# A change to a kernel

A Trainium2 kernel in raw Bass. Each change is traced through the code before it is run; then its result is given, and at the end why.

## The inputs

The reference program's inputs, by name, type and shape:

~~~text
L0_attn_inputs: float32 [8, 512, 128]
L0_attn_wq0: float32 [128, 128]
L0_attn_wq1: float32 [128, 128]
L0_attn_wk0: float32 [128, 128]
L0_attn_wk1: float32 [128, 128]
L0_attn_wv: float32 [128, 128]
L0_attn_wo: float32 [128, 128]
L0_attn_l0: float32 [8]
L0_attn_l1: float32 [8]
L0_attn_l2: float32 [8]
L0_attn_l3: float32 [8]
L0_attn_ln_w: float32 [16, 8]
L0_attn_ln_b: float32 [16, 8]
L0_ffn_gate_w: float32 [128, 4]
L0_ffn_gate_b: float32 [4]
L0_ffn_sw1: float32 [2, 128, 512]
L0_ffn_sb1: float32 [2, 512]
L0_ffn_sw2: float32 [2, 512, 128]
L0_ffn_sb2: float32 [2, 128]
L0_ffn_rw1: float32 [4, 128, 512]
L0_ffn_rb1: float32 [4, 512]
L0_ffn_rw2: float32 [4, 512, 128]
L0_ffn_rb2: float32 [4, 128]
L1_attn_Wq: float32 [128, 128]
L1_attn_bq: float32 [128]
L1_attn_Wk: float32 [128, 128]
L1_attn_bk: float32 [128]
L1_attn_Wv: float32 [128, 128]
L1_attn_bv: float32 [128]
L1_attn_Wo: float32 [128, 128]
L1_attn_bo: float32 [128]
L1_ffn_router_w: float32 [64, 128]
L1_ffn_correction_bias: float32 [64]
L1_ffn_up_w: float32 [64, 128, 64]
L1_ffn_down_w: float32 [64, 64, 128]
L1_ffn_shared_up_w: float32 [128, 256]
L1_ffn_shared_down_w: float32 [256, 128]
L2_attn_ln_w: float32 [128]
L2_attn_ln_b: float32 [128]
L2_attn_Wq: float32 [128, 128]
L2_attn_Wk: float32 [128, 128]
L2_attn_Wv: float32 [128, 256]
L2_attn_conv_q: float32 [128, 4]
L2_attn_conv_k: float32 [128, 4]
L2_attn_conv_v: float32 [256, 4]
L2_attn_Wb: float32 [128, 4]
L2_attn_Wa: float32 [128, 4]
L2_attn_A_log: float32 [4]
L2_attn_dt_bias: float32 [4]
L2_attn_Wg: float32 [128, 256]
L2_attn_norm_w: float32 [64]
L2_attn_Wo: float32 [256, 128]
L2_ffn_gate_w: float32 [128, 8]
L2_ffn_gate_b: float32 [8]
L2_ffn_w1: float32 [8, 128, 512]
L2_ffn_b1: float32 [8, 512]
L2_ffn_w2: float32 [8, 512, 128]
L2_ffn_b2: float32 [8, 128]
L3_attn_Wq: float32 [128, 1024]
L3_attn_Wk: float32 [128, 1024]
L3_attn_Wv: float32 [128, 1024]
L3_attn_Wo: float32 [1024, 128]
L3_attn_bo: float32 [128]
L3_attn_rel_pos_bias: float32 [16, 128]
L3_ffn_w_gate: int32 [384, 128]
L3_ffn_w_up: int32 [384, 128]
L3_ffn_w_down: int32 [128, 384]
~~~

## The kernel

This version passes the check below. Parts that the changes do not touch are left out, as marked.

~~~python
from contextlib import ExitStack, contextmanager
import numpy as np
import concourse.bass as bass
from concourse import mybir
P = 128
D = 128
B, T = 8, 512
NT = B * T // P
QT = T // P
EPS = 1e-5
ALU = mybir.AluOpType
ACT = mybir.ActivationFunctionType
# ... lines 13 to 16 left out
class Phase:
    def __init__(self, nc, ctx, name, tail):
        self.nc, self.ctx, self.name, self.sems, self.tail = nc, ctx, name, [], tail
    def sb(self, name, shape, dt=F32):
        return self.ctx.enter_context(self.nc.sbuf_tensor(f"{self.name}_{name}", shape, dt))
    def ps(self, name, shape, dt=F32):
        return self.ctx.enter_context(self.nc.psum_tensor(f"{self.name}_{name}", shape, dt))
    def sem(self, name):
        s = self.ctx.enter_context(self.nc.semaphore(f"{self.name}_{name}"))
        self.sems.append(s)
        return s
# ... lines 28 to 40 left out
def scaled(eng, n, per, plus=0):
# ... lines 42 to 44 left out
class Chain:
    def __init__(self, eng, sem, per):
        self.eng, self.sem, self.per, self.k = eng, sem, per, 0
    def step(self, n):
        self.base, self.k = scaled(self.eng, n, self.per), 0
# ... lines 50 to 59 left out
def norm_phase(nc, R, name, combine, ahead, second=None, store=None):
    with phase(nc, name) as p:
# ... lines 62 to 77 left out
        with nc.Block() as block:
# ... lines 79 to 93 left out
            def _(act):
# ... lines 95 to 115 left out
                def leave2(n):
                    act.wait_ge(s_pM, n + 1)
                    nc.scalar.activation(seq(R.xn2T, n), pM[:, n % 2], ACT.Identity, bias=second[1], scale=second[0]).then_inc(s_xM, 1)
# ... lines 119 to 152 left out
            def _(dve):
# ... lines 154 to 170 left out
                def offset(n):
# ... lines 172 to 193 left out
class At:
    def __init__(self, eng, i):
        self.eng, self.i, self.bases = eng, i, {}
    def __call__(self, per, plus):
        if isinstance(self.i, int):
            return self.i * per + plus
        if per not in self.bases:
            self.bases[per] = self.eng.snap(self.i * per)
        return self.bases[per] + plus
def run_bodies(eng, count, body):
    body(0, True, False)
    with eng.Fori(1, count - 1) as i:
        body(i, False, False)
    body(count - 1, False, True)
NH, DH = 16, 8
STACK = 9 * DH
STEPS0 = 48
# ... lines 211 to 236 stand in the diff
        for a, b, many in RUNS:
            rows = slice(row, row + many * DH)
            for dst, side, f in ((self.qs, 0, a), (self.ks, 1, b)):
                src = self.parts[side, bass.ds(n * self.GH, self.GH), :, f:f + many, :, :].rearrange("n m k d t -> (k d) (n m) t")
                sp.dma_start(dst[rows, u], src).then_inc(self.s_in[u], 16)
            row += many * DH
def project_phase(nc, R, name, M2, early, parts, vtok, arr, qscale=False, mean=None):
    w, bias, extra, s_w = early
    with phase(nc, name) as p:
# ... lines 246 to 249 left out
        ps = p.ps("ps", [P, 2, T])
# ... lines 251 to 272 left out
        with nc.Block() as block:
            @block.sync
            def _(sp):
                arr.constants(sp)
                def body(i, first, last):
                    at = At(sp, i)
                    for g in range(2 * M2):
# ... lines 280 to 285 left out
                        for k in range(3):
                            dst = parts[m % 2, bass.ds((i * 2 + u) * NH, NH), m // 2, 2 - k if m % 2 else k, :, :]
                            sp.dma_start(dst, part[:, g % 4, k]).then_inc(s_put[g % 4], 16)
# ... lines 289 to 322 left out
            def _(act):
                act.wait_ge(s_w, 16 * nw)
                def body(i, first, last):
                    at = At(act, i)
                    for u in range(2):
                        for m in range(M2):
# ... lines 329 to 338 left out
                            for dst in (full[:, g % 2], part[:, g % 4, 0]):
                                ins = nc.scalar.activation(dst, ps[:, g % 2], ACT.Identity, bias=bias[:, m:m + 1],
                                                           scale=qsc[:, 0:1] if qscale and m % 2 == 0 else 1.0)
# ... lines 342 to 349 left out
                        if mean is not None:
                            act.wait_ge(s_mean, at(2, u + 1))
                            nc.scalar.activation(mean["sum"][:, bass.ds((i * 2 + u) * QT, QT), :], pm[:, u, :QT * NH].rearrange("p (q h) -> p q h", h=NH), ACT.Copy).then_inc(s_mcp, 1)
                run_bodies(act, NBODY, body)
            @block.vector
            def _(dve):
                dve.wait_ge(s_w, 16 * nw)
                def body(i, first, last):
                    at = At(dve, i)
                    for u in range(2):
                        for m in range(M2):
# ... lines 361 to 370 left out
                            if mean is not None and m == 1:
# ... lines 372 to 378 left out
def attend_phase(nc, R, name, maps, arr, vtok, heads, lamb=None, negmax=None, aside=None):
    N = B * NH
    UN = 4
    GH = UN // maps
    NG = N // GH
    NB = 4
    causal = arr.masks is not None
    NX = arr.NX
# ... lines 387 to 418 stand in the diff
        s_mr = [p.sem(f"mr{u}") for u in range(NB)]
        s_p1 = p.sem("p1")
        s_mx = p.sem("mx")
        s_mt = p.sem("mt")
        s_mp = p.sem("mp")
        s_p2 = p.sem("p2")
        s_e = p.sem("e")
# ... lines 426 to 431 stand in the diff
        s_cut = p.sem("cut")
# ... lines 433 to 445 stand in the diff
                def load(at, i, h, free):
                    if not free:
                        sp.wait_ge(s_p2, of(at, NP2, h - NB, NP2))
                    arr.load(sp, i * NB + h, h % NB)
                def maxima(at, h):
                    sp.wait_ge(s_mp, of(at, 1, h, 1))
                    for k in range(3):
                        dst = qs[K1 + k:K1 + k + 1, h % NB].rearrange("r x (j q) -> r (x j) q", q=P)
                        sp.dma_start(dst, mp[:, h % 2, k]).then_inc(s_mr[h % NB], 16)
# ... lines 455 to 467 left out
            def _(pool):
                pool.wait_ge(arr.s_c, 16)
                nc.gpsimd.memset(vtok[:, :, :, DH:], 1.0)
                pool.drain()
                def split(at, h, early):
                    pool.wait_ge(s_m0, of(at, 1, h, 1))
                    if not early:
                        pool.wait_ge(s_mr[(h - 2) % NB], at(48, 48 * ((h - 2) // NB + 1)))
                    pool.nop(nofuse=True)
                    for k in range(3):
                        ins = nc.gpsimd.tensor_copy(mp[:, h % 2, k], m0[:, k])
                        if k < 2:
                            pool.drain()
                            nc.gpsimd.tensor_tensor(m0[:, k + 1], m0[:, k], mp[:, h % 2, k], ALU.subtract)
                            pool.drain()
                    ins.then_inc(s_mp, 1)
                def values(at, i, g, early):
                    if not early:
                        pool.wait_ge(s_pv, of(at, QT, g - 2, QT))
                    n = bass.ds((i * NB + g) * GH, GH)
# ... lines 488 to 498 stand in the diff
                        split(at, 0, True)
                        if causal:
                            values(at, i, 0, True)
                    for g in range(NB):
                        more = not (last and g + 1 >= NB)
                        if not causal:
                            values(at, i, g, first and g < 2)
                            if more:
                                split(at, g + 1, first and g + 1 < 2)
                            continue
                        for c in range(NP2):
# ... lines 510 to 516 stand in the diff
            def _(pe):
                pe.wait_ge(arr.s_ce, 32)
                if causal:
# ... lines 520 to 537 stand in the diff
                    ins.then_inc(s_p1, 1)
                def turn_maxima(at, h, early):
# ... lines 540 to 578 stand in the diff
                    if first:
                        for c in range(NP1):
# ... lines 581 to 587 stand in the diff
                            for c in PLAN[s]:
                                if not (last and g + 2 >= NB):
                                    pass1(at, g + 2, c, False)
                            h = g + (s + 1) // NP2
                            if not (last and h >= NB):
# ... lines 593 to 628 stand in the diff
                        act.wait_ge(s_tr, of(at, 1, g, -1))
                    nc.scalar.activation(oT[:, g % 2], pO[:, :], ACT.Copy).then_inc(s_oT, 1)
                def body(i, first, last):
                    at = At(act, i)
# ... lines 633 to 639 stand in the diff
                run_bodies(act, COUNT, body)
            @block.vector
# ... lines 642 to 659 stand in the diff
                    else:
# ... lines 661 to 691 stand in the diff
                    if first:
                        for c in range(NP1):
                            extreme(at, 0, c)
                        negate(at, i, 0, True)
                        for c in range(NP1):
                            extreme(at, 1, c)
                    for g in range(NB):
                        for s in range(NP2):
                            for c in PLAN[s]:
                                if not (last and g + 2 >= NB):
                                    extreme(at, g + 2, c)
                            if aside is not None and s % 2:
# ... lines 704 to 714 stand in the diff
    with phase(nc, name) as p:
        norm = mask is None
        hb = p.sb("hb", [P, 4, QT, NH * DH])
        hc = p.sb("hc", [P, 4, NH * QT, DH])
        hT = p.sb("hT", [P, 2, T])
        eps = p.sb("eps", [P, 1])
        mu = p.sb("mu", [P, 2, QT * NH])
        var = p.sb("var", [P, 2, QT * NH])
        rs = p.sb("rs", [P, 2, QT * NH])
        sq = p.sb("sq", [P, 2, NH * QT, DH])
        pT = p.ps("pT", [P, 2, T])
        pY = p.ps("pY", [P, 2, QT, D])
        s_eps, s_c, s_sq, s_var, s_rs, s_h, s_t, s_hT, s_y, s_out = (
            p.sem(k) for k in ("eps", "c", "sq", "var", "rs", "h", "t", "hT", "y", "out"))
        wide = lambda a: a.rearrange("p (g o) -> p g o", o=1).broadcast_to([P, QT * NH, DH])
        four = lambda a: a.rearrange("p q (h d) -> p q h d", d=DH)
        src = lambda n: heads[:, n * NH * QT:(n + 1) * NH * QT, :].rearrange("p (h q) d -> p q h d", q=QT)
        with nc.Block() as block:
            @block.vector
            def _(dve):
                V = nc.vector
                def center(n):
                    own = heads[:, n * NH * QT:(n + 1) * NH * QT, :]
                    V.reduce_sum(mu[:, n % 2], own, AX.X)
                    dve.drain()
                    V.scalar_tensor_tensor(out=hc[:, n % 4], in0=wide(mu[:, n % 2]), scalar=-1.0 / DH, in1=own, op0=ALU.mult, op1=ALU.add).then_inc(s_c, 1)
# ... lines 741 to 745 left out
                def scale(n):
# ... lines 747 to 751 left out
                    V.tensor_tensor(hb[:, n % 4].rearrange("p q (h d) -> p h q d", d=DH), hc[:, n % 4].rearrange("p (h q) d -> p h q d", q=QT),
                                    rs[:, n % 2].rearrange("p (h q o) -> p h q o", q=QT, o=1).broadcast_to([P, NH, QT, DH]), ALU.mult).then_inc(s_h, 1)
# ... lines 754 to 779 left out
            def _(act):
# ... lines 781 to 785 left out
                def root(n):
# ... lines 787 to 789 left out
                    nc.scalar.activation(rs[:, n % 2], var[:, n % 2], ACT.Sqrt, bias=eps[:, :], scale=1.0 / DH).then_inc(s_rs, 1)
                def leave(n):
# ... lines 792 to 794 left out
                    if norm:
                        nc.scalar.activation(hT[:, n % 2], pT[:, n % 2], ACT.Identity, bias=extra[:, 1:2], scale=extra[:, 0:1]).then_inc(s_hT, 1)
# ... lines 797 to 839 left out
                    if n + 1 < B:
                        turn(n + 1)
                    project(n)
def layer0_attention(nc, R, t, early, out):
    with ExitStack() as ctx:
        keep = lambda name, shape: ctx.enter_context(nc.sbuf_tensor(name, shape, F32))
        heads = keep("heads0", [P, B * NH * QT, DH])
# ... lines 847 to 853 stand in the diff
def logits_phase(nc, R, name, early, NE, lg, xT=None, func=ACT.Copy):
    xT = R.xnT if xT is None else xT
    w, b, s_w = early
    with phase(nc, name) as p:
        lT = p.sb("lT", [NE, 2, T])
        pl = p.ps("pl", [P, 2, T])
        pt = p.ps("pt", [P, 2, T])
# ... lines 861 to 896 left out
def top2_phase(nc, R, name, lg, NE, lower, wts, normalise, capacity=None, constants=None):
    with phase(nc, name) as p:
        mx = p.sb("mx", [P, NT, 1])
# ... lines 900 to 905 left out
        s_c, s_sub, s_exp, s_sel, s_cnt = p.sem("c"), p.sem("sub"), p.sem("exp"), p.sem("sel"), p.sem("cnt")
# ... lines 907 to 915 left out
        with nc.Block() as block:
# ... lines 917 to 923 left out
            def _(act):
                act.wait_ge(s_sub, 1)
                nc.scalar.activation(pr[:, :, :], pr[:, :, :], ACT.Exp).then_inc(s_exp, 1)
# ... lines 927 to 935 left out
            def _(dve):
# ... lines 937 to 939 left out
                nc.vector.tensor_tensor(pr[:, :, :], lg[:, :, :], wide(mx[:, :, :]), ALU.subtract).then_inc(s_sub, 1)
# ... lines 941 to 972 left out
def turn_weights_phase(nc, R, name, wts, NE, wT, b2=None):
    with phase(nc, name) as p:
# ... lines 975 to 979 left out
        s_b, s_st, s_t, s_wt, s_f, s_out = p.sem("b"), p.sem("st"), p.sem("t"), p.sem("wt"), p.sem("f"), p.sem("out")
# ... lines 981 to 1040 left out
def experts_phase(nc, R, name, NE, w1, b1, w2, wts, U=4):
# ... lines 1042 to 1058 left out
        IT = 2 * B
# ... lines 1060 to 1153 left out
def pick_phase(nc, R, name, negmax, total, count, mask, comb, NE, cT, s_out):
    with phase(nc, name) as p:
        N = B * NH
        GONE = -3.0e38
        sp_ = p.sb("sp", [P, QT, N])
        sT = p.sb("sT", [P, T])
        m8 = p.sb("m8", [P, 8])
        mk = p.sb("mk", [P, T])
        pT = p.ps("pT", [P, T])
        pM = p.ps("pM", [P, T])
        s_sp, s_t, s_mk, s_m = p.sem("sp"), p.sem("t"), p.sem("mk"), p.sem("m")
# ... lines 1165 to 1167 left out
        scale = DH ** -0.5
        with nc.Block() as block:
# ... lines 1170 to 1188 left out
            def _(dve):
# ... lines 1190 to 1199 left out
                full, more = divmod(count, 8)
# ... lines 1201 to 1227 left out
def layer1_attention(nc, R, t, early, out, sc, consts, s_in, comb, cT):
    with ExitStack() as ctx:
        keep = lambda name, shape: ctx.enter_context(nc.sbuf_tensor(name, shape, F32))
# ... lines 1231 to 1235 left out
        parts = nc.dram_tensor("parts1", (2, B * NH, 1, 3, DH, T), BF16).ap()
# ... lines 1237 to 1245 left out
def routing(nc, name, sc, consts, s_in, comb):
    NE, G = 64, 8
    CH = 4
# ... lines 1249 to 1256 left out
        gs = p.sb("gs", [P, CH, G])
# ... lines 1258 to 1265 left out
        V = nc.vector
# ... lines 1267 to 1333 left out
    PER = 2
    SLOTS = 2 * B // PER
# ... lines 1336 to 1345 left out
        s_c = [p.sem(f"c{n}") for n in range(SLOTS)]
# ... lines 1347 to 1353 left out
        IT = 2 * B
# ... lines 1355 to 1465 left out
        IT = 2 * U
# ... lines 1467 to 1546 left out
        S = p.sb("S", [P, RING, T])
        nm = p.sb("nm", [P, 2, IR])
        E = p.sb("E", [P, IR, T])
        Z = p.sb("Z", [P, 2, IR])
        rz = p.sb("rz", [P, 2, IR])
        WT = p.sb("WT", [P, RING, T])
        oT = p.sb("oT", [P, T])
        pA = p.ps("pA", [P, T])
        pS = p.ps("pS", [P, 2, 2, T])
        pT = p.ps("pT", [P, 2, T])
        pO = p.ps("pO", [P, T])
# ... lines 1558 to 1563 left out
        s_mx = p.sem("mx")
        s_e = p.sem("e")
# ... lines 1566 to 1573 left out
        s_add = p.sem("add")
# ... lines 1575 to 1651 left out
                def weigh(at, t_, first):
                    u, _, j = split(2 * t_)
                    if j == 0:
                        m = t_ // QT
                        pe.wait_ge(s_pc, at(3 * PAIRS, 3 * m + 3))
                        if not (first and m == 0):
                            pe.wait_ge(s_oc, at(PAIRS, m))
                    if (2 * t_ % IR in BY_ACT) != ((2 * t_ + 1) % IR in BY_ACT):
                        wait_copy(pe, at, 2 * t_)
                    wait_copy(pe, at, 2 * t_ + 1)
                    for k in range(j + 1):
                        for h in range(2):
                            cols = HALVES[h]
                            ins = nc.tensor.matmul(pO[cols, j * P:(j + 1) * P], v[:, u, k, cols], WT[:, (2 * t_ + h) % RING, k * P:(k + 1) * P],
                                                   start=(k == 0), stop=(k == j), skip_group_check=True)
                    ins.then_inc(s_o, 1)
# ... lines 1668 to 1834 left out
        s_al, s_e, s_az, s_g = (p.sem(k) for k in ("al", "e", "az", "g"))
# ... lines 1836 to 1963 left out
    PER = N // PARTS
# ... lines 1965 to 2039 left out
        s_T, s_Lm, s_Y, s_Yc, s_Z = ([p.sem(f"{n}{v}") for v in range(2)] for n in ("T", "Lm", "Y", "Yc", "Z"))
# ... lines 2041 to 2047 left out
        def blocks(dst, lhs, rhs, n=C):
# ... lines 2049 to 2227 left out
        S = p.sb("S", [P, 2, 2, HALF, HV])
# ... lines 2229 to 2233 left out
        pS = p.ps("pS", [P, 2, T])
        pO = p.ps("pO", [P, 2, T])
        s_z = p.sem("z")
        HP = P // 2
        s_st = p.sem("st")
# ... lines 2239 to 2241 left out
        IT = 4
# ... lines 2243 to 2247 left out
        both = lambda a: a.rearrange("p b (o i) -> p b o i", o=1).broadcast_to([P, HALF, 2, C])
        mine = own[:, :].rearrange("p (o a i) -> p o a i", o=1, i=1).broadcast_to([P, HALF, 2, C])
# ... lines 2250 to 2374 left out
def output2_phase(nc, R, name, o, wg, nw, wo, xn, y_all, xr, moe, rows, old, gather, begun, s_get):
    SPAN = NC2 * HV // D
    PARTS = HALF
# ... lines 2378 to 2389 left out
        py = p.ps("py", [P, 2, T])
# ... lines 2391 to 2512 left out
        mx = p.sb("mx", [P, NT, 1])
# ... lines 2514 to 2518 left out
        base = p.sb("base", [P, 1, NE])
# ... lines 2520 to 2530 left out
        s_c, s_sub, s_exp, s_sel, s_cnt = p.sem("c"), p.sem("sub"), p.sem("exp"), p.sem("sel"), p.sem("cnt")
# ... lines 2532 to 2633 left out
def packed_experts_phase(nc, R, name, NE, CAP, w1, b1, w2, b2, xin, yout, s_in, n_in, behind, decaying):
    U, Q, RING = 4, CAP // P, 3
    HW = CAP // 2
    with phase(nc, name) as p:
# ... lines 2638 to 2650 left out
        s_st = [p.sem("st0"), p.sem("st1")]
        rows = lambda a, e: a[e * CAP:(e + 1) * CAP, :].rearrange("(q p) d -> p q d", p=P)
        with nc.Block() as block:
            @block.sync
            def _(sp):
# ... lines 2656 to 2661 left out
                def places(e):
                    sp.dma_start(xi[:, e % RING], rows(xin, e)).then_inc(s_w[e % RING], 16)
# ... lines 2664 to 2742 left out
def layer2_attention(nc, R, t, moe, gate, early, al, s_al):
    with ExitStack() as ctx:
        keep = lambda name, shape: ctx.enter_context(nc.sbuf_tensor(name, shape, F32))
        park = {n: nc.dram_tensor(f"park_{n}", (P, NT, D), F32).ap() for n in "xs"}
# ... lines 2747 to 2750 left out
        kb, inv, at_ = keep("kb", [P, B * T]), keep("inv", [P, B * T]), keep("at", [P, B * T])
        free, row = inv[:, :], 8 * H2
# ... lines 2753 to 2789 left out
        with phase(nc, "tiles") as p:
            cs = p.sb("cs", [P, 8, C])
            own = p.sb("own", [P, 2])
# ... lines 2793 to 2801 left out
            with phase(nc, "rows") as p2:
                rows = [p2.sb(f"r{j}", [P, NT, D]) for j in range(2)]
                s_get = [p2.sem(f"get{n}") for n in range(HALF)]
                def gather(m):
                    n, j = divmod(m, 2)
                    nc.gpsimd.indirect_dma_start(rows[j][:, n], None, moe.yout, bass.IndirectOffsetOnAxis(ap=moe.get[:, n, j:j + 1], axis=0)).then_inc(s_get[n * HALF // NT], 16)
# ... lines 2808 to 2811 left out
def layer0(nc, R, t, before):
    with phase(nc, "pre0") as p:
# ... lines 2814 to 2817 left out
        def ahead(sp):
# ... lines 2819 to 2830 left out
def layer1(nc, R, t, before):
    with phase(nc, "pre1") as p:
# ... lines 2833 to 2839 left out
        def ahead(sp):
# ... lines 2841 to 2852 left out
            for k in range(NE2 * CAP2 // (ZR * P)):
                sp.dma_start(R.moe.xin[k * ZR * P:(k + 1) * ZR * P, :].rearrange("(p q) d -> p (q d)", p=P), t["zeros"]).then_inc(R.moe.s_zero, 16)
            sp.dma_start(R.moe.yout[NE2 * CAP2:, :], t["zeros"][0:1, :D]).then_inc(R.moe.s_zero, 16)
# ... lines 2856 to 2859 left out
def layer2(nc, R, t, before):
    with ExitStack() as ctx:
        R.xn2T = ctx.enter_context(nc.sbuf_tensor("xn2T", [P, B * T], F32))
        moe = R.moe
        moe.wj = ctx.enter_context(nc.sbuf_tensor("moe_w", [P, NT, 2], F32))
        moe.put = ctx.enter_context(nc.sbuf_tensor("moe_put", [P, NT, 2], I32))
        moe.get = ctx.enter_context(nc.sbuf_tensor("moe_get", [P, NT, 2], I32))
        with phase(nc, "pre2") as p:
# ... lines 2868 to 2871 left out
            def ahead(sp):
# ... lines 2873 to 2879 left out
def layer3(nc, R, t, before):
    with phase(nc, "pre3") as p:
        bo, wo = p.sb("bo", [P, QT * D]), p.sb("wo", [P, 8, P])
        wi = p.sb("wi", [P, 3, 3, P], I32)
        s_c, s_in = p.sem("c"), p.sem("in")
        def ahead(sp):
# ... lines 2886 to 2893 left out
def layout(inp):
# ... lines 2895 to 2901 left out
    t["zero4"] = np.zeros((P, 4), np.float32)
    t["zero1"] = np.zeros((P, 1), np.float32)
    q, c = np.arange(P)[:, None], np.arange(T + (QT - 1) * P)[None, :]
    dist = (c - (QT - 1) * P) - q
    slopes = 2.0 ** (-8.0 * np.arange(1, NH + 1) / NH)
    t["gain0"] = np.tile(slopes, (P, B)).astype(np.float32)
    pos, one = np.arange(T), np.ones(T)
    hi, lo8 = pos // 256 * 256, pos % 256
    edge = (np.arange(1, STEPS0 + 1) * T // (STEPS0 + 1))[:, None]
    early, late = np.where(pos[None] < edge, -1e30, 0.0), np.where(pos[None] >= edge, 1.0, 0.0)
    t["ext0"] = f(np.stack([[one, one, -hi, -lo8] + [0 * one] * 3 + list(early), [hi, lo8, one, one] + [one] * 3 + list(late)]).transpose(1, 0, 2).astype(np.float32))
# ... lines 2913 to 2919 stand in the diff
        e, _, ff = w1.shape
        u = ff // P
        return (f(w1), f(b1.reshape(e, u, P).transpose(2, 0, 1)), f(w2.reshape(e, u, P, D).transpose(0, 2, 1, 3).reshape(e, P, u * D)))
    t["gw0"], t["gb0"] = f(inp["L0_ffn_gate_w"]), f(inp["L0_ffn_gate_b"][:, None])
    t["w1_0"], t["b1_0"], t["w2_0"] = experts(*(np.concatenate([inp[f"L0_ffn_r{k}"], inp[f"L0_ffn_s{k}"]]) for k in ("w1", "b1", "w2")))
    t["b2_0"] = np.concatenate([inp["L0_ffn_rb2"], inp["L0_ffn_sb2"]])
    for n in (4, 8):
        t[f"lower{n}"] = rows(np.tril(np.ones((n, n)), -1).reshape(1, n * n).astype(np.float32), n * n)
# ... lines 2928 to 2931 left out
    t["hmask"] = np.repeat(np.eye(NH, dtype=np.float32), DH, 0)
    t["gain1"] = np.full((P, B * NH), DH ** -0.5, np.float32)
    t["rw1"], t["rb1"] = f(inp["L1_ffn_router_w"].T), np.zeros((64, 1), np.float32)
# ... lines 2935 to 2972 left out
    masks = [np.where((i // (2 * s) == j // (2 * s)) & (i // s > j // s), -1.0, 0.0) for s in (1, 2, 4, 8, 16)]
    consts = masks + [np.eye(C), np.broadcast_to(i == 0, (C, C)), np.broadcast_to(i > 0, (C, C))]
    t["tiles2"] = f(np.tile(np.stack(consts, 1).astype(np.float32), (H2, 1, 1)))
    own = np.repeat(np.tile(np.eye(2), (H2 // 2, 1)), C, 0)
# ... lines 2977 to 2981 left out
def program(nc, t, out, layers=(0, 1, 2, 3), dbg=None):
    with ExitStack() as ctx:
        R = Resident()
        def keep(name, shape, dt=F32):
            return ctx.enter_context(nc.sbuf_tensor(name, shape, dt))
        R.x = keep("x", [P, NT, D])
        R.xnT = keep("xnT", [P, B * T])
        R.s = keep("s", [P, NT, D])
        R.f = keep("f", [P, NT, D])
        R.ident = keep("ident", [P, P])
        R.lam, R.ln2 = keep("lam", [P, 1]), keep("ln2", [P, 2])
        R.ext0 = nc.dram_tensor("ext0_b", (7 + STEPS0, 2, T), BF16).ap()
        R.ext1 = nc.dram_tensor("ext1_b", (3, 2, T), BF16).ap()
        R.masks = nc.dram_tensor("masks_b", (P, 3, P), BF16).ap()
        R.moe = Packed()
        R.moe.xin = nc.dram_tensor("moe_in", (NE2 * CAP2 + 2 * B * T, D), F32).ap()
        R.moe.yout = nc.dram_tensor("moe_out", (NE2 * CAP2 + 1, D), F32).ap()
# ... lines 2999 to 3005 left out
def load_phase(nc, R, t):
    with phase(nc, "load") as p:
# ... lines 3008 to 3011 left out
        x0, x1, mk = p.sb("x0", [7 + STEPS0, 2, T]), p.sb("x1", [3, 2, T]), p.sb("mk", [P, 3, P])
        b0, b1, mb = p.sb("b0", [7 + STEPS0, 2, T], BF16), p.sb("b1", [3, 2, T], BF16), p.sb("mb", [P, 3, P], BF16)
        s_in, s_l, s_dot, s_e, s_c, s_cb, s_out = (p.sem(k) for k in ("in", "l", "dot", "e", "c", "cb", "out"))
        with nc.Block() as block:
            @block.sync
            def _(sp):
                xs = t["x"].rearrange("b (q p) d -> p (b q) d", p=P)
                sp.dma_start(x0[:, :, :], t["ext0"]).then_inc(s_c, 16)
                sp.dma_start(x1[:, :, :], t["ext1"]).then_inc(s_c, 16)
                sp.dma_start(mk[:, :, :], t["masks"]).then_inc(s_c, 16)
                for k in range(4):
                    sp.dma_start(l[:, k], t[f"l{k}"].partition_broadcast(P)).then_inc(s_l, 16)
                for h in range(4):
                    sp.dma_start(R.x[:, h * 8:(h + 1) * 8, :], xs[:, h * 8:(h + 1) * 8, :]).then_inc(s_in, 16)
                sp.dma_start(R.ident[:, :], t["ident"]).then_inc(s_in, 16)
# ... lines 3027 to 3095 left out
~~~

## The check

Each version is built for the chip and then run in the instruction-level simulator with its race detector on. The run must end, and the outputs must be finite and agree with the reference within bounds. A version can fail by a data race, a semaphore race, a deadlock, NaN or inf, wrong values, a read of memory that it has not written, or a refusal by the build. The simulator fills memory that was never written with NaN and refuses most reads of bytes that still belong to an earlier tile. The race detector takes semaphore waits and drains, with what follows from them, as order. Queue order serves between TensorE's matmuls and transposes, except in the row-tile case below; on another engine it does not order a compute instruction's write after an earlier compute instruction's read, whatever the distance. It also counts as data races, when nothing orders them, two engines on one PSUM bank and 32-partition quadrant, reads included; two matmuls from different row tiles of one tiling mode into one bank and quadrant; and two Pool instructions in which different Q7 cores both read or both write the same 16 partitions, the cores being counted from each operand's start partition. A wait on an engine's compute instruction covers its earlier compute instructions. Most reads of SBUF or PSUM bytes last written under another tensor's name are refused, padding included.

## Change 1, to the kernel above

~~~diff
--- before.py
+++ after.py
@@ -211,26 +211,24 @@
 RUNS = ((0, 0, 3), (0, 1, 2), (0, 2, 1), (1, 0, 2), (2, 0, 1))
 class Arrivals:
     UN, NB = 4, 4
-    def __init__(self, p, maps, parts, ext, gain, masks=None, later=None):
+    def __init__(self, p, maps, parts, ext, gain, masks=None):
         self.GH = self.UN // maps
         self.NX = 0 if masks is None else 4
         self.NS = 0 if masks is None else STEPS0
         self.NL = 2 * len(RUNS) * 16
-        self.parts, self.ext, self.gain, self.masks, self.later_of = parts, ext, gain, masks, later
+        self.parts, self.ext, self.gain, self.masks = parts, ext, gain, masks
         K2 = STACK + self.NX + 3 + self.NS
         self.qs = p.sb("qs", [K2, self.NB, self.UN, T], BF16)
         self.ks = p.sb("ks", [K2, self.NB, self.UN, T], BF16)
         self.gains = p.sb("gains", [P, B * NH])
         self.mb = None if masks is None else p.sb("mb", [P, 3, P], BF16)
-        self.later = None if masks is None else p.sb("later", [P, T])
-        self.s_c, self.s_ce, self.s_mk, self.s_lt = p.sem("c"), p.sem("ce"), p.sem("mk"), p.sem("lt")
+        self.s_c, self.s_ce, self.s_mk = p.sem("c"), p.sem("ce"), p.sem("mk")
         self.s_in = [p.sem(f"in{u}") for u in range(self.NB)]
     def constants(self, sp):
         for k, dst in enumerate((self.qs, self.ks)):
             sp.dma_start(dst[STACK:, :].rearrange("r b x t -> r (b x) t"), self.ext[:, k:k + 1].broadcast_to([self.NX + 3 + self.NS, self.NB * self.UN, T])).then_inc(self.s_ce, 16)
         if self.masks is not None:
             sp.dma_start(self.mb[:, :, :], self.masks).then_inc(self.s_mk, 16)
-            sp.dma_start(self.later[:, :], self.later_of).then_inc(self.s_lt, 16)
         sp.dma_start(self.gains[:, :], self.gain).then_inc(self.s_c, 16)
     def load(self, sp, n, u):
         row = 0
@@ -387,32 +385,50 @@
     K1, K2 = STACK + NX, STACK + NX + 3
     IT = UN * QT
     DV = DH + 1
+    q0 = lambda kt: kt * P if causal else 0
     if causal:
         CELLS = [((0, 1, 2, 3), 0), ((0, 1), 1), ((0,), 2), ((2, 3), 1), ((1,), 2), ((0,), 3), ((2,), 2), ((3,), 2), ((1,), 3), ((2,), 3), ((3,), 3)]
-        PLAN = ((0,), (1, 2), (3,), (4, 5), (6,), (7, 8), (9,), (10,))
-        WIDE = 2
-        BY_DVE = 2
+        PLAN = ((0,), (1,), (2, 3), (4,), (5,), (6,), (7,), (8, 9), (10,), ())
+        XCELLS = [((x, 0),) for x in range(UN)] + [((x, 1), (x, 3)) for x in range(UN)] + [((x, 2), (x + 1, 2)) for x in range(0, UN, 2)]
+        ORDER = (0, 1, 3, 2)
+        WEIGHS = {6: (0,), 12: (1, 3, 2)}
+        RESULTS, TURNS, STORES = 3, 5, (6, 7, 8)
+        SB, XB = 3, 3
+        NE = len(XCELLS)
     else:
         CELLS = [((x, x), j) for x in range(UN) for j in range(0, QT, 2)]
         PLAN = tuple((s // 2,) if s % 2 == 0 else () for s in range(16))
-        WIDE = 1
-    NP1, NP2 = len(CELLS), UN * QT // WIDE
-    PER = NP2 // QT
-    SLOTS = QT if causal else 2
+        XCELLS = [((x, kt),) for kt in range(QT) for x in range(UN)]
+        ORDER = (0, 1, 2, 3)
+        WEIGHS = {4: (0,), 8: (1,), 12: (2,), 16: (3,)}
+        RESULTS, TURNS, STORES = 2, 8, (10, 12, 14)
+        SB, XB = 2, 2
+        NE = 8
+    NP1, NP2 = len(CELLS), len(XCELLS)
+    cell_of = {xk: c for c, cell in enumerate(XCELLS) for xk in cell}
+    ready = {kt: 1 + max(c for (x, k), c in cell_of.items() if k == kt) for kt in range(QT)}
+    offset = {xk: sum(T - q0(k) for _, k in cell[:n]) for cell in XCELLS for n, xk in enumerate(cell)}
+    def ring(per, many):
+        of = [k % many for k in range(NB * per)]
+        if (NB * per) % many == 1:
+            of[-1] = of[-3]
+        last = [max(q for q in range(k - NB * per, k) if of[q % (NB * per)] == of[k]) - k for k in range(NB * per)]
+        return of, last
+    BANK1, LAST1 = ring(NP1, SB)
+    BANK2, LAST2 = ring(NP2, XB)
     with phase(nc, name) as p:
         qs, ks, gains, mb, s_in = arr.qs, arr.ks, arr.gains, arr.mb, arr.s_in
         mx = p.sb("mx", [P, NB, IT])
         m0 = p.sb("m0", [IT, 3, P])
         mp = p.sb("mp", [IT, 2, 3, P], BF16)
-        E = p.sb("E", [P, SLOTS, UN, T])
-        seen = p.sb("seen", [P, 2, T]) if causal else None
+        E = p.sb("E", [P, NE, T])
         vs = p.sb("vs", [P, 2, GH, QT, DV])
         gs = p.sb("gs", [P, 2, GH])
         oT = p.sb("oT", [P, 2, T])
         rz = p.sb("rz", [P, QT, UN])
         o1 = p.sb("o1", [P, GH, QT, DH])
-        pS = p.ps("pS", [P, 2, T] if causal else [P, 2, 2 * T])
-        pX = p.ps("pX", [P, 2, WIDE, T])
+        pS = p.ps("pS", [P, SB, T if causal else 2 * T])
+        pX = p.ps("pX", [P, XB, T])
         pO = p.ps("pO", [P, T])
         pMT = p.ps("pMT", [P, T])
         s_z = p.sem("z")
@@ -426,6 +442,8 @@
         s_pv = p.sem("pv")
         s_oT = p.sem("oT")
         s_tr = p.sem("tr")
+        s_rz = p.sem("rz")
+        s_o1 = p.sem("o1")
         s_st = p.sem("st")
         s_vs = p.sem("vs")
         s_m0 = p.sem("m0")
@@ -433,13 +451,9 @@
         COUNT = NG // NB
         NL = arr.NL
         w1 = lambda j: (j + 1) * P if causal else T
-        q0 = lambda kt: kt * P if causal else 0
         of = lambda at, per, h, k: at(NB * per, per * h + k)
-        def places(c):
-            w = T - q0(c // PER)
-            if WIDE * w > T or WIDE == 1:
-                return pX[:, c % 2, :, :w], True
-            return pX[:, c % 2, 0, :WIDE * w].rearrange("p (n w) -> p n w", n=WIDE), False
+        turned = pMT[:, :QT * UN * DV]
+        tops = pMT[:IT, T - P:]
         with nc.Block() as block:
             @block.sync
             def _(sp):
@@ -488,11 +502,11 @@
                     nc.gpsimd.tensor_copy(gs[:, g % 2], gains[:, n])
                     nc.gpsimd.tensor_copy(vs[:, g % 2], vtok[:, n, :, :]).then_inc(s_vs, 1)
                 def cut(at, g, c):
-                    kt, xp = divmod(c, PER)
-                    own = E[:, kt, WIDE * xp:WIDE * (xp + 1), :P]
+                    first, many = offset[XCELLS[c][0]], len(XCELLS[c])
+                    own = E[:, c, :P] if many == 1 else E[:, c].rearrange("p (n w) -> p n w", w=P)[:, 0::offset[XCELLS[c][1]] // P]
                     pool.wait_ge(s_e, of(at, NP2, g, c + 1))
                     pool.nop(nofuse=True)
-                    nc.gpsimd.affine_select(own, own, [[0, WIDE], [1, P]], ALU.is_ge, 0.0, base=0, channel_multiplier=-1).then_inc(s_cut, 1)
+                    nc.gpsimd.affine_select(own, own, [[1, P]] if many == 1 else [[0, many], [1, P]], ALU.is_ge, 0.0, base=0, channel_multiplier=-1).then_inc(s_cut, 1)
                 def body(i, first, last):
                     at = At(pool, i)
                     if first:
@@ -510,7 +524,7 @@
                             cut(at, g, c)
                             if c == 1 and more:
                                 split(at, g + 1, first and g + 1 < 2)
-                            if c == 4 and more:
+                            if c == 6 and more:
                                 values(at, i, g + 1, first and g + 1 < 2)
                 run_bodies(pool, COUNT, body)
             @block.tensor
@@ -520,18 +534,18 @@
                     pe.wait_ge(arr.s_mk, 16)
                 pe.wait_ge(s_z, 1)
                 def pass1(at, h, c, early):
-                    u, (xs, j), bank = h % NB, CELLS[c], (h * NP1 + c) % 2
+                    u, (xs, j), k = h % NB, CELLS[c], (h * NP1 + c) % (NB * NP1)
+                    bank, free = BANK1[k], h * NP1 + c + LAST1[k] + 1
                     if c == 0:
                         pe.wait_ge(s_in[u], at(NL, NL * (h // NB + 1)))
-                    if not (early and c < 2):
-                        pe.wait_ge(s_mx, of(at, NP1, h, c - 1))
+                    if not (early and free <= 0):
+                        pe.wait_ge(s_mx, at(NB * NP1, free))
                     w = w1(j)
-                    masked = causal and j < BY_DVE
                     for n, x in enumerate(xs):
                         q = j if causal else j + n
                         ins = nc.tensor.matmul(pS[:, bank, n * w:(n + 1) * w], qs[:K1, u, x, q * P:(q + 1) * P], ks[:K1, u, x, :w],
-                                               start=(n == 0 or not causal), stop=not masked, skip_group_check=True)
-                    if masked:
+                                               start=(n == 0 or not causal), stop=not causal, skip_group_check=True)
+                    if causal:
                         many = len(xs)
                         dst = pS[:, bank, :many * w].rearrange("p (n w) -> p n w", n=many)[:, :, w - P:]
                         ins = nc.tensor.matmul(dst, mb[:, 2], mb[:, 0:1].broadcast_to([P, many, P]), start=False, stop=True, skip_group_check=True)
@@ -540,39 +554,39 @@
                     pe.wait_ge(s_mx, of(at, NP1, h, NP1))
                     if not (early and h == 0):
                         pe.wait_ge(s_m0, of(at, 1, h, 0))
-                    if not (early and h < 3):
-                        pe.wait_ge(s_st, of(at, 1, h, -2))
-                    nc.tensor.transpose(pMT[:IT, :P], mx[:, h % NB], R.ident[:, :]).then_inc(s_mt, 1)
+                    nc.tensor.transpose(tops, mx[:, h % NB], R.ident[:, :]).then_inc(s_mt, 1)
                 def pass2(at, g, c, early):
-                    kt, xp = divmod(c, PER)
+                    k = (g * NP2 + c) % (NB * NP2)
+                    bank, free = BANK2[k], g * NP2 + c + LAST2[k] + 1
                     if c == 0:
                         pe.wait_ge(s_mr[g % NB], at(48, 48 * (g // NB + 1)))
-                    if not (early and c < 2):
-                        pe.wait_ge(s_e, of(at, NP2, g, c - 1))
-                    dst, apart = places(c)
-                    for n in range(WIDE):
-                        x = WIDE * xp + n
-                        ins = nc.tensor.matmul(dst[:, n], ks[:, g % NB, x, kt * P:(kt + 1) * P], qs[:, g % NB, x, q0(kt):],
-                                               start=(apart or n == 0), stop=True, skip_group_check=True)
+                    if not (early and free <= 0):
+                        pe.wait_ge(s_e, at(NB * NP2, free))
+                    for n, (x, kt) in enumerate(XCELLS[c]):
+                        o, w = offset[x, kt], T - q0(kt)
+                        ins = nc.tensor.matmul(pX[:, bank, o:o + w], ks[:, g % NB, x, kt * P:(kt + 1) * P], qs[:, g % NB, x, q0(kt):],
+                                               start=(n == 0), stop=True, skip_group_check=True)
                     ins.then_inc(s_p2, 1)
                 def weigh(at, g, kt, early):
                     if kt == 0:
                         pe.wait_ge(s_vs, of(at, 1, g, 1))
                         if not early:
                             pe.wait_ge(s_oT, of(at, 1, g, 0))
-                    pe.wait_ge(s_cut if causal else s_e, of(at, NP2, g, PER * (kt + 1)))
+                    pe.wait_ge(s_cut if causal else s_e, of(at, NP2, g, ready[kt]))
                     w = T - q0(kt)
                     for x in range(UN):
-                        ins = nc.tensor.matmul(pO[32 * x:32 * x + DV, q0(kt):], vs[:, g % 2, x // maps, kt], E[:, kt % SLOTS, x, :w],
-                                               start=(kt == 0), stop=(kt == QT - 1), tile_position=(0, 32 * x), skip_group_check=True)
+                        o = offset[x, kt]
+                        ins = nc.tensor.matmul(pO[32 * x:32 * x + DV, q0(kt):], vs[:, g % 2, x // maps, kt], E[:, cell_of[x, kt] % NE, o:o + w],
+                                               start=(kt == ORDER[0]), stop=(kt == ORDER[-1]), tile_position=(0, 32 * x), skip_group_check=True)
                     ins.then_inc(s_pv, 1)
-                def turn_results(at, g, early, ahead):
+                def turn_results(at, g, early):
                     pe.wait_ge(s_oT, of(at, 1, g, 1))
-                    pe.wait_ge(s_m0, of(at, 1, g, 1 + ahead))
                     if not early:
                         pe.wait_ge(s_st, of(at, 1, g, 0))
+                    mine = R.ident[:, :].rearrange("p (x w) -> p x w", x=UN)[:, :, :DV]
                     for j in range(QT):
-                        ins = nc.tensor.transpose(pMT[:, j * P:(j + 1) * P], oT[:, g % 2, j * P:(j + 1) * P], R.ident[:, :])
+                        ins = nc.tensor.matmul(turned[:, j * UN * DV:(j + 1) * UN * DV].rearrange("p (x w) -> p x w", x=UN), oT[:, g % 2, j * P:(j + 1) * P], mine,
+                                               start=True, stop=True)
                     ins.then_inc(s_tr, 1)
                 def body(i, first, last):
                     at = At(pe, i)
@@ -581,7 +595,7 @@
                             pass1(at, 0, c, True)
                         turn_maxima(at, 0, True)
                         for c in range(NP1):
-                            pass1(at, 1, c, False)
+                            pass1(at, 1, c, True)
                         pass2(at, 0, 0, True)
                     for g in range(NB):
                         for s in range(NP2):
@@ -593,36 +607,32 @@
                                 pass2(at, h, (s + 1) % NP2, first and h == 0)
                             if s == 0 and not (last and g + 1 >= NB):
                                 turn_maxima(at, g + 1, first)
-                            if causal and s == 1 and not (first and g == 0):
-                                weigh(at, g - 1, 2, False)
-                                weigh(at, g - 1, 3, False)
-                            if causal and s == 5:
-                                weigh(at, g, 0, first and g == 0)
-                                weigh(at, g, 1, first and g == 0)
-                            if not causal and s == 0 and not (first and g == 0):
-                                weigh(at, g - 1, QT - 1, False)
-                            if not causal and s % PER == 0 and s:
-                                weigh(at, g, s // PER - 1, first and g == 0)
-                            if s == NP2 // 2 and not (first and g == 0):
-                                turn_results(at, g - 1, first and g == 1, 1 if last and g + 1 >= NB else 2)
+                            for kt in WEIGHS.get(s + NP2, ()):
+                                if not (first and g == 0):
+                                    weigh(at, g - 1, kt, first and g == 1)
+                            for kt in WEIGHS.get(s, ()):
+                                weigh(at, g, kt, first and g == 0)
+                            if s == TURNS and not (first and g == 0):
+                                turn_results(at, g - 1, first and g == 1)
                     if last:
-                        if causal:
-                            weigh(at, NB - 1, 2, False)
-                        weigh(at, NB - 1, QT - 1, False)
-                        turn_results(at, NB - 1, False, 0)
+                        for s in range(NP2, 2 * NP2):
+                            for kt in WEIGHS.get(s, ()):
+                                weigh(at, NB - 1, kt, False)
+                        turn_results(at, NB - 1, False)
                 run_bodies(pe, COUNT, body)
             @block.scalar
             def _(act):
                 def expo(at, g, c, first):
-                    kt, xp = divmod(c, PER)
+                    x, kt = XCELLS[c][0]
                     if c == 0:
                         act.wait_ge(s_vs, of(at, 1, g, 1))
                     act.wait_ge(s_p2, of(at, NP2, g, c + 1))
-                    if xp == 0 and not (first and g == 0 and kt < SLOTS):
-                        act.wait_ge(s_pv, of(at, QT, g, kt - SLOTS + 1))
-                    w = T - q0(kt)
-                    gain_of = WIDE * xp // maps
-                    nc.scalar.activation(E[:, kt % SLOTS, WIDE * xp:WIDE * (xp + 1), :w], places(c)[0], ACT.Exp, scale=gs[:, g % 2, gain_of:gain_of + 1]).then_inc(s_e, 1)
+                    if x == 0 and not (first and g == 0 and c < NE):
+                        old = c - NE
+                        held = max(ORDER.index(k) for _, k in XCELLS[old % NP2])
+                        act.wait_ge(s_pv, of(at, QT, g, old // NP2 * QT + held + 1))
+                    gain_of = x // maps
+                    nc.scalar.activation(E[:, c % NE], pX[:, BANK2[(g * NP2 + c) % (NB * NP2)]], ACT.Exp, scale=gs[:, g % 2, gain_of:gain_of + 1]).then_inc(s_e, 1)
                 def results(at, g, early):
                     act.wait_ge(s_pv, of(at, QT, g, QT))
                     if not early:
@@ -633,7 +643,7 @@
                     for g in range(NB):
                         for s in range(NP2):
                             expo(at, g, s, first)
-                            if s == (2 if causal else PER // 2) and not (first and g == 0):
+                            if s == RESULTS and not (first and g == 0):
                                 results(at, g - 1, first and g < 3)
                     if last:
                         results(at, NB - 1, False)
@@ -642,18 +652,9 @@
             def _(dve):
                 V = nc.vector
                 V.memset(pO[:, :], 0.0).then_inc(s_z, 1)
-                if causal:
-                    dve.wait_ge(arr.s_lt, 16)
                 def extreme(at, h, c):
-                    (xs, j), bank = CELLS[c], (h * NP1 + c) % 2
+                    (xs, j), bank = CELLS[c], BANK1[(h * NP1 + c) % (NB * NP1)]
                     dve.wait_ge(s_p1, of(at, NP1, h, c + 1))
-                    if causal and j >= BY_DVE:
-                        k, w = xs[0] * QT + j, w1(j)
-                        dve.wait_ge(s_mx, of(at, NP1, h, c - 1))
-                        dve.nop(nofuse=True)
-                        V.tensor_tensor_reduce(out=seen[:, c % 2, :w], in0=pS[:, bank, :w], in1=arr.later[:, T - w:], scale=1.0, scalar=-3.0e38,
-                                               op0=ALU.add, op1=ALU.max, accum_out=mx[:, h % NB, k:k + 1]).then_inc(s_mx, 1)
-                        return
                     src = pS[:, bank, :len(xs) * w1(j)].rearrange("p (n w) -> p n w", n=len(xs))
                     if causal:
                         dst = mx[:, h % NB].rearrange("p (x j) -> p x j", j=QT)[:, xs[0]:xs[0] + len(xs), j]
@@ -661,31 +662,35 @@
                         dst = mx[:, h % NB, xs[0] * QT + j:xs[0] * QT + j + 2]
                     V.reduce_max(dst, src, AX.X).then_inc(s_mx, 1)
                 def negate(at, i, h, early):
-                    dve.drain()
                     if negmax is not None:
+                        dve.wait_ge(s_mx, of(at, NP1, h, NP1))
                         V.tensor_scalar(negmax[:, bass.ds((i * NB + h) * IT, IT)], mx[:, h % NB], -DH ** -0.5, None, ALU.mult)
                     dve.wait_ge(s_mt, of(at, 1, h, 1))
                     if not early:
                         dve.wait_ge(s_mp, of(at, 1, h, 0))
                     dve.nop(nofuse=True)
-                    V.tensor_scalar(m0[:, 0], pMT[:IT, :P], -1.0, None, ALU.mult).then_inc(s_m0, 1)
-                def store(at, i, g, k):
-                    res = pMT[:, :].rearrange("p (j x d) -> p x j d", j=QT, x=UN)
+                    V.tensor_scalar(m0[:, 0], tops, -1.0, None, ALU.mult).then_inc(s_m0, 1)
+                def store(at, i, g, k, early):
+                    res = turned.rearrange("p (j x d) -> p x j d", j=QT, x=UN)
                     inv = rz[:, :, :].rearrange("p j (x o) -> p x j o", o=1)
                     dst = heads[:, bass.ds((i * NB + g) * GH * QT, GH * QT), :].rearrange("p (x j) d -> p x j d", j=QT)
                     shape = [P, GH, QT, DH]
-                    dve.drain()
                     if k == 0:
+                        if not early:
+                            dve.wait_ge(s_st, of(at, 1, g, 0))
                         dve.wait_ge(s_tr, of(at, 1, g, 1))
-                        V.reciprocal(rz[:, :, :].rearrange("p j x -> p x j"), res[:, :, :, DH])
+                        V.reciprocal(rz[:, :, :].rearrange("p j x -> p x j"), res[:, :, :, DH]).then_inc(s_rz, 1)
                     elif k == 1 and maps == 1:
+                        dve.wait_ge(s_rz, of(at, 1, g, 1))
                         V.tensor_tensor(dst, res[:, :, :, :DH], inv.broadcast_to(shape), ALU.mult).then_inc(s_st, 1)
                     elif k == 1:
+                        dve.wait_ge(s_rz, of(at, 1, g, 1))
                         for x in range(GH):
                             V.scalar_tensor_tensor(out=o1[:, x], in0=res[:, 2 * x + 1, :, :DH], scalar=lamb[:, 0:1],
-                                                   in1=inv[:, 2 * x + 1].broadcast_to(shape[:1] + shape[2:]), op0=ALU.mult, op1=ALU.mult)
-                        V.tensor_tensor(dst, res[:, 0::2, :, :DH], inv[:, 0::2].broadcast_to(shape), ALU.mult)
+                                                   in1=inv[:, 2 * x + 1].broadcast_to(shape[:1] + shape[2:]), op0=ALU.mult, op1=ALU.mult).then_inc(s_o1, 1)
+                        V.tensor_tensor(dst, res[:, 0::2, :, :DH], inv[:, 0::2].broadcast_to(shape), ALU.mult).then_inc(s_o1, 1)
                     elif maps == 2:
+                        dve.wait_ge(s_o1, of(at, 3, g, 3))
                         V.tensor_tensor(dst, dst, o1[:, :, :, :], ALU.add).then_inc(s_st, 1)
                 def body(i, first, last):
                     at = At(dve, i)
@@ -704,11 +709,11 @@
                                 aside(dve, i, g * NP2 // 2 + s // 2)
                             if s == 1 and not (last and g + 1 >= NB):
                                 negate(at, i, g + 1, False)
-                            if 5 <= s * 8 // NP2 and s * 8 % NP2 == 0 and not (first and g == 0):
-                                store(at, i, g - 1, s * 8 // NP2 - 5)
+                            if s in STORES and not (first and g == 0):
+                                store(at, i, g - 1, STORES.index(s), first and g == 1)
                     if last:
                         for k in range(3):
-                            store(at, i, NB - 1, k)
+                            store(at, i, NB - 1, k, False)
                 run_bodies(dve, COUNT, body)
 def outproj_phase(nc, R, name, heads, early, mask=None):
     w, extra, s_w, loads = early
@@ -847,7 +852,7 @@
         vtok = keep("v0", [P, B * NH, QT, DH + 1])
         parts = nc.dram_tensor("parts0", (2, B * NH, 2, 3, DH, T), BF16).ap()
         with phase(nc, "arr0") as p:
-            arr = Arrivals(p, 2, parts, R.ext0, t["gain0"], R.masks, t["later0"])
+            arr = Arrivals(p, 2, parts, R.ext0, t["gain0"], R.masks)
             project_phase(nc, R, "proj0", 4, early, parts, vtok, arr, qscale=True)
             attend_phase(nc, R, "att0", 2, arr, vtok, heads, lamb=R.lam)
         outproj_phase(nc, R, "out0", heads, out)
@@ -2913,7 +2918,6 @@
     t["ext1"] = f(np.stack([np.zeros((3, T)), np.ones((3, T))]).transpose(1, 0, 2).astype(np.float32))
     later = np.where(np.arange(P)[None] > np.arange(P)[:, None], np.float32(-1e30), np.float32(0))
     t["masks"] = f(np.stack([later, later.T, np.eye(P, dtype=np.float32)], 1))
-    t["later0"] = f(np.concatenate([np.zeros((P, T - P), np.float32), later.astype(np.float32)], 1))
     t["qscale0"] = np.repeat(DH ** -0.5 / slopes, DH)[:, None].astype(np.float32)
     t["ln0"] = np.ascontiguousarray(np.stack([inp["L0_attn_ln_w"].reshape(-1), inp["L0_attn_ln_b"].reshape(-1)], 1))
     def experts(w1, b1, w2):
~~~

### Trace

1. Hunks in order.
 - Arrivals: drops SBUF tensor `later`, its DMA and semaphore `s_lt`.
 - attend_phase setup: new `XCELLS`, `ORDER`, `WEIGHS`, `RESULTS/TURNS/STORES`, rings `BANK1/LAST1`, `BANK2/LAST2`; E becomes [P, NE, T]; `seen` is gone; in the causal form pS has SB banks, and pX has XB.
 - New semaphores `s_rz`, `s_o1`; `turned` and `tops` are two column ranges of pMT.
 - Pool: `cut` works on cells, and `values` moves to c == 6.
 - PE: pass1 masks every causal cell; turn_maxima loses its `s_st` wait; turn_results loses its `s_m0` wait and uses matmuls into `turned`; the weigh schedule is a table.
 - ACT: `expo` works per cell. DVE: `tensor_tensor_reduce` is gone, drains are replaced by waits, stores go by `STORES`.
 - layer0_attention and layout: the `later0` argument and table are dropped.

2. Space. Causal PSUM: pS 3 banks, pX 3, pO 1, pMT 1, which is 8. Non-causal: pS [P,2,1024] is 4, pX 2, pO 1, pMT 1, again 8. E shrinks from 32 KiB to 10·2048 = 20 KiB per partition in the causal case. Non-causal E was 2·4·512 and is now 8·512, the same. Nothing grows.

3. Do the causal cells fill a bank? Four cells (x,0) have 512 columns; four (x,1),(x,3) have 384+128; two (x,2),(x+1,2) have 256+256. All ten have 512, so `expo` copying the whole `pX[:, bank]` reads only written columns. Its gain index `x // maps` is shared by x and x+1 with maps = 2. The cut takes blocks 0 and 3 (`384 // P` = 3), or blocks 0 and 2, which are the diagonal ones.

4. Rings. BANK1 causal has 44 entries over 3 banks. k=0 has LAST −2 (42 is bank 0), k=1 −2 (43 is bank 1), k=2 −5, then −3. First body: free is −1, 0, −2, then 1 at k=3, so `early and free <= 0` skips exactly the first uses. BANK2 has 40 entries, 40 % 3 == 1, so entry 39 moves to bank 1; k=0 then waits for 36, k=1 for 39, and 39 waits for 37. Two cells in a row never share a bank.

5. E reuse, causal. c=0: old=−10, held=0, wait s_pv ≥ 4g−3, the weigh of (g−1, kt 0). c=4: held = max(1,2), wait 4g−1. c=8: held 3, wait 4g. Cells 1..3, 5..7 and 9 follow on ACT. PE issues kt 1,3,2 of g−1 at s=2, after pass2(g,3), which needs only s_e of (g,0); no cycle arises. `ready` is 4, 8, 10, 8 for kt 0..3, and weigh waits s_cut to that count. Non-causal NE = 8: c=8 needs weigh(g,0), issued at s=4; c=12 needs weigh(g,1), at s=8; c=0 needs kt 2 of g−1, at its s=12; c=4 needs kt 3, at s=0. All are issued in time.

6. The pO accumulation has start at kt 0 and stop at kt 2 (causal ORDER). Tile positions (0,32x) are column tiles on separate quadrants. The kt 0 weigh waits s_oT, so ACT has left pO. It closes.

7. DVE drains. Reciprocal into rz waits the former s_st and increments s_rz; k=1 waits it. With maps 2, two GH instructions plus one make 3 increments of s_o1, and k=2 waits `of(at, 3, g, 3)`. Reuse of o1 is covered by the s_st wait at k=0. The negmax read waits s_mx for all of h. These close.

8. turn_results operands: `mine` is 4 runs of 9 columns of the identity, output 36 columns at j·36, four groups filling 144 of `turned`. `tops` is columns 384..511 on partitions 0..15. Data never overlap, but both lie in one bank and both touch quadrant 0, so PE writes and DVE reads of pMT must still be ordered. The Trainium skill states that a different address in the same bank and quadrant still collides.

9. Can turn_maxima(g+1) at s=0 meet DVE's store(g−2) reads? It waits `s_mx` for all cells of g+1. Extreme cell 10 of g+1 is issued in iteration g−1 at s=8, after stores k=0 and k=1 at s=6 and 7. Store k=2 reads no PSUM. Non-causal: cell 7 at s=14 follows the stores at 10 and 12. The dropped `s_st` wait is thus replaced. In the last body turn_maxima(3) at g=2 uses extremes issued in g=1, so it is covered too.

10. Can turn_results(g−1) at s=TURNS meet DVE's negate(g+1), which reads `tops` at s=1 of iteration g? The removed line was `pe.wait_ge(s_m0, of(at, 1, g, 1 + ahead))`, with ahead=2 requiring negate(g+1). In a middle trip, PE at s=5 has just run pass1(g+2, 6), waiting for extreme(g+2, 3), issued by DVE at s=2, after negate at s=1. That orders it. Non-causal at s=8: pass1(g+2, 4) waits extreme cell 2, issued at DVE s=4; also ordered.

11. Last body, g=2. `if not (last and g + 2 >= NB)` is false (4 ≥ 4), so neither pass1 nor extreme runs. But `if s == 1 and not (last and g + 1 >= NB)` still runs negate(3), and turn_maxima(3) runs at s=0. What does PE wait on between that transpose and turn_results(1)?
 - pass2(2, 2..6): s_e of ACT. `expo` waits s_vs (values(2), put out by Pool during iteration 1), s_p2 and s_pv.
 - weigh(1; 1,3,2) at s=2: s_cut of group 1, cut by Pool before split(3).
 - turn_results(1): s_oT for group 1, from ACT after s_pv of group 1 (and an s_tr of PE's own); s_st ≥ the count for group 0, whose store was in iteration 1, before negate(3).
 None follows negate(3).

12. Could Pool carry it? split(3) waits s_m0 of negate(3), and cut(2,2) onward follow it. The first PE wait on those is weigh(2,0) at s=6, needing cut 4 of group 2; turn_results was already issued at s=5. pass2(3,0), which waits s_mr[3], comes at s=9. In the non-causal form weigh waits s_e, and no chain from split(3) reaches s=8 either. Thus DVE's `V.tensor_scalar(m0[:, 0], tops, ...)` and PE's matmul into `turned` have no order in that trip.

13. Other last-body cases: turn_results(2) at g=3 waits s_st for store(1), which DVE issued in iteration 2 after negate(3). turn_results(3) waits store(2). Only g=2 is bare.

14. Weighing. Data, counts and cells check out, and no deadlock was found. Normally DVE reads `tops` long before s=5, so values are likely right in practice, but the missing order is certain on every schedule of the last body's third trip. The detector counts an unordered PE write and DVE read of one bank and quadrant as a data race. The forecast is a PSUM bank conflict on pMT between turn_results(1) and negate(3), met first in layer 0's attention.

Verdict before the run: it fails with a data race (chance of passing: 17 in 100).

### Result

The version failed with a data race.

~~~text
PsumBankConflict: PSUM bank conflict (core 0): PE WRITE(att0_pMT) and the earlier DVE READ(att0_pMT) both use PSUM bank 7, partitions 0-31, and nothing orders them: the earlier instruction is DVE instruction #1257 and engine PE is only synchronized with DVE instructions through #1256.
Prior Instruction I-4583 : DVE TensorScalarPtr out=[dt.float32@att0_m0_set:[[384, 16], [1, 128]]] in=[dt.float32@att0_pMT_set+384:[[512, 16], [1, 128]], -1] op0=AluOpType.mult reverse0=False op1=AluOpType.bypass reverse1=False apply_transpose=False is_tensor_scalar_addr=False is_scalar_tensor_tensor=False is_tensor_tensor_scan=False negate_second_output=False  update:S[att0_m0]++1
Current Instruction I-3487 :  PE Matmult wait:S[att0_st]>=61 out=[dt.float32@att0_pMT_set:[[512, 128], [1, 36]]] in=[dt.float32@ident_set:[[128, 128], [32, 4], [1, 9]], dt.float32@att0_oT_set+512:[[1024, 128], [1, 128]]] start_tensor_calc=True stop_tensor_calc=True tile_size=(128, 128) tile_position=(0, 0) 
~~~

## Trying a fix

Steps 11 and 12 found it. The matmul's `S[att0_st]>=61` is `turn_results(1)` in layer 0's last body (4·15 + 1), on bank 7; the read, DVE #1257, is `negate(3)` on `tops`. PE is synchronized only through #1256. A wait on `s_m0` must order them.

~~~diff
--- before.py
+++ after.py
@@ -614,4 +614,5 @@
                                 weigh(at, g, kt, first and g == 0)
                             if s == TURNS and not (first and g == 0):
+                                pe.wait_ge(s_m0, of(at, 1, g, 1 if last and g + 1 >= NB else 2))
                                 turn_results(at, g - 1, first and g == 1)
                     if last:
~~~

`negate(g + 1)` brings `s_m0` to g + 2 within the body; the last trip needs only g + 1. The final `turn_results` is covered by `s_st`. No cycle: the negate needs the transpose at s = 0, an earlier split and cells up to s = 1, all before `TURNS`. The remaining risk is a second fault in layer 1, where `aside` is not printed and the drains are gone. Chance of passing: 85 in 100.

The patched version passed the check.

The run confirms that the added `s_m0` wait cures the fault and that layer 1 hides no second one that the check sees; the patched version was not run on a chip. The wait restores a line that the change removed. It adds order only in the last body at g=2, where PE may no longer turn results before `negate(3)`; elsewhere the order already held. It could also stand inside `turn_results`. No run tested the non-causal form alone.

## Why change 1 failed

Two engines on one PSUM bank and 32-partition quadrant need order even at disjoint columns. The check states this rule, and the Trainium skill's PSUM page agrees: such accesses still collide, with error 1004 and bad reads. Before the change, `pe.wait_ge(s_m0, of(at, 1, g, 1 + ahead))` gave that order. A run on the chip would go wrong if the two overlap; no chip run is shown.

The trace in hindsight. The forecast was right, and steps 11 and 12 decided it; they hold. Step 2's "Nothing grows" fits only the totals: the causal pS goes from two banks to three while pX goes from four to three. The result confirms that the wait removed in step 10 mattered, although a middle trip does not need it. The first run stopped in att0, and the patched version has the wait in both forms, so the gap that step 12 claims for the non-causal form was never shown by a run.

To carry over. When a wait is removed because a later chain seems to imply it, rerun the chain in every kind of trip, the first and the last included, where the instructions that carried it may be skipped.
